# A change to a kernel

A Trainium2 kernel in Tile for eight cores. Each change is traced through the code before it is run; then its result is given, and at the end why.

## The inputs

From the reference program:

~~~python
kernel_name = 'mk_seq_postln_d1_jaxref_r4_2bd950'
~~~

The reference program's inputs, by name, type and shape, before any split over the cores:

~~~text
L0_attn_x: bfloat16 [2, 2048, 256]
L0_attn_time_decay: bfloat16 [256]
L0_attn_time_first: bfloat16 [256]
L0_attn_time_mix_k: bfloat16 [1, 1, 256]
L0_attn_time_mix_v: bfloat16 [1, 1, 256]
L0_attn_time_mix_r: bfloat16 [1, 1, 256]
L0_attn_Wk: bfloat16 [256, 256]
L0_attn_Wv: bfloat16 [256, 256]
L0_attn_Wr: bfloat16 [256, 256]
L0_attn_Wo: bfloat16 [256, 256]
L0_ffn_W1: bfloat16 [8, 256, 1024]
L0_ffn_b1: bfloat16 [8, 1024]
L0_ffn_W2: bfloat16 [8, 1024, 256]
L0_ffn_b2: bfloat16 [8, 256]
L0_ffn_Wg: bfloat16 [256, 8]
L0_ffn_bg: bfloat16 [8]
~~~

## The kernel

This version passes the check below.

~~~python
import numpy as np
import concourse.bass as bass
from concourse import mybir
from concourse.kernels.custom_comms.operand import get_peer_info
from concourse.libnrt import ArmIdentity
BF = mybir.dt.bfloat16
FP = mybir.dt.float32
HF = mybir.dt.float16
I32 = mybir.dt.int32
U32 = mybir.dt.uint32
ALU = mybir.AluOpType
ACT = mybir.ActivationFunctionType
ENG = mybir.EngineType
X = mybir.AxisListType.X
P = 128
T = 512
NT = 4
C = 256
E = 8
F = 1024
NEG = -1.0e30
FLOOR = -1.0e20
WARM = 7
ORDER = [0, 2, 4, 6, 1, 3, 5, 7]
def input_shard_spec():
    return {}
def _rank_table():
    tab = np.zeros((8, 32), np.float32)
    for r in range(8):
        b, q = divmod(r, 4)
        tab[r, 0] = 0.0 if q == 0 else 1.0
        for s in range(8):
            bs, qs = divmod(s, 4)
            if bs == b and qs < q:
                tab[r, 1 + s] = 512.0 * (q - 1 - qs)
                tab[r, 9 + s] = 0.0
            else:
                tab[r, 1 + s] = 0.0
                tab[r, 9 + s] = NEG
    return tab
def _to_rank0(arm):
    by_logical = {ArmIdentity(k, n=128).logical: ArmIdentity(k, n=128).pa for k in range(128)}
    rank = arm.logical % 8
    return rank, get_peer_info(arm.pa, by_logical[arm.logical - rank])
def kernel(tc, ins, outs):
    nc = tc.nc
    out = outs[0][:, :, :].flatten_outer_dims()
    x = ins["L0_attn_x"][:, :, :].flatten_outer_dims()
    tab = nc.inline_tensor(_rank_table(), name="rank_table")
    with (
        tc.sbuf_pool(name="const", bufs=1) as cp,
        tc.sbuf_pool(name="rot", bufs=2) as rp,
        tc.psum_pool(name="ps", bufs=2) as pp,
        tc.manual_schedule(),
    ):
        _body(tc, nc, ins, out, x, tab, cp, rp, pp)
def _body(tc, nc, ins, out, x, tab, cp, rp, pp):
    V, S, G, PE, Q = nc.vector, nc.scalar, nc.gpsimd, nc.tensor, nc.sync
    groups = [list(range(8))]
    def bank(tag, shape, dt=FP, bufs=2):
        return pp.tile(shape, dt, tag=tag, bufs=bufs, name="bank_" + tag)
    def sb(name, shape, dt=FP, tag=None):
        return cp.tile(shape, dt, name=name, tag=tag or name)
    xs = sb("xs", [P, NT, C], BF)
    prow = sb("prow", [6, P], BF)
    prow2 = sb("prow2", [6, P], BF)
    rt = sb("rt", [P, 32])
    wsb = {n: sb("w" + n, [P, 2, C], BF) for n in ("Wk", "Wv", "Wr", "Wo")}
    pid = Q.partition_id()
    S.preload_act_table_set("exp_and_others")
    for n in ("k", "v", "r", "o"):
        S.dma_start(wsb["W" + n][:], ins["L0_attn_W" + n][:, :].rearrange("(o p) c -> p o c", p=P))
    idf = sb("idf", [P, P])
    G.memset(idf[:], 0.0)
    G.affine_select(out=idf[:], in_=idf[:], compare_op=ALU.not_equal, fill=1.0, base=0, pattern=[[-1, P]], channel_multiplier=1)
    for j, n in enumerate(("k", "v", "r")):
        G.dma_start(prow[2 * j : 2 * j + 2, :], ins["L0_attn_time_mix_" + n][:, :, :].flatten().rearrange("(o p) -> o p", p=P))
    G.dma_start(prow2[0:2, :], ins["L0_attn_time_decay"][:].rearrange("(o p) -> o p", p=P))
    G.dma_start(prow2[2:4, :], ins["L0_attn_time_first"][:].rearrange("(o p) -> o p", p=P))
    Q.dma_start(xs[:], x[bass.ds(pid * T, T), :].rearrange("(i p) c -> p i c", p=P))
    Q.dma_start(prow2[4:6, :], x[bass.ds((pid * T + 4095) % 4096, 1), :].rearrange("a (o p) -> (a o) p", p=P))
    Q.dma_start(rt[:], tab[bass.ds(pid, 1), :].partition_broadcast(P))
    wg = sb("wg", [P, 2, E], BF)
    Q.dma_start(wg[:], ins["L0_ffn_Wg"][:, :].rearrange("(o p) e -> p o e", p=P))
    bgr = sb("bgr", [1, E], BF)
    Q.dma_start(bgr[:], ins["L0_ffn_bg"][:].unsqueeze(0))
    brow = sb("brow", [80, P], BF)
    Q.dma_start(brow[0:64, :], ins["L0_ffn_b1"][:, :].rearrange("e (f p) -> (e f) p", p=P))
    Q.dma_start(brow[64:80, :], ins["L0_ffn_b2"][:, :].rearrange("e (f p) -> (e f) p", p=P))
    w1, w2 = {}, {}
    for e in ORDER:
        w1[e] = sb(f"w1_{e}", [P, 2, F], BF)
        w2[e] = sb(f"w2_{e}", [P, 8, C], BF)
    def load_expert(e):
        Q.dma_start(w1[e][:], ins["L0_ffn_W1"][e, :, :].rearrange("(o p) f -> p o f", p=P))
        Q.dma_start(w2[e][:], ins["L0_ffn_W2"][e, :, :].rearrange("(o p) d -> p o d", p=P))
    load_expert(ORDER[0])
    load_expert(ORDER[1])
    wz = sb("wz", [P, T], BF)
    V.memset(wz[:], 0.0)
    idb = sb("idb", [P, P], BF)
    V.tensor_copy(idb[:], idf[:])
    nidb = sb("nidb", [P, P], BF)
    V.tensor_scalar_mul(nidb[:], idf[:], -1.0)
    ones = sb("ones", [P, P], BF)
    V.memset(ones[:], 1.0)
    eps = sb("eps", [P, 1])
    V.memset(eps[:], 1.0e-5)
    iot = sb("iot", [P, 1024], HF)
    G.iota(iot[:], pattern=[[1, 1024]], base=1, channel_multiplier=0, allow_small_or_imprecise_dtypes=True)
    utri = sb("utri", [P, P], BF)
    G.memset(utri[:], 1.0)
    G.affine_select(out=utri[:], in_=utri[:], compare_op=ALU.is_gt, fill=0.0, base=0, pattern=[[1, P]], channel_multiplier=-1)
    tokid = sb("tokid", [P, NT])
    G.iota(tokid[:], pattern=[[128, NT]], base=1, channel_multiplier=1, allow_small_or_imprecise_dtypes=True)
    iota8 = sb("iota8", [P, E])
    G.iota(iota8[:], pattern=[[1, E]], base=0, channel_multiplier=0, allow_small_or_imprecise_dtypes=True)
    every = [sb(f"every{i}", [P, 7, C], BF) for i in range(NT)]
    xr = sb("xr", [P, 2, C + E], BF)
    zr = sb("zr", [P, 2, C + E], BF)
    G.memset(xr[:], 0.0)
    for ct in range(2):
        G.tensor_copy(xr[:, ct, ct * P : (ct + 1) * P], idb[:])
    G.tensor_copy(xr[:, :, C : C + E], wg[:])
    sta = sb("sta", [48, P])
    str_ = sb("str_", [6, P])
    cc = tc.collective(replica_groups=groups, shared_outs=[sta[:]], sems=1)
    c1 = cc.__enter__()
    warm = bank("k", [P, T])
    for _ in range(WARM):
        PE.matmul(warm[:], lhsT=wz[:, 0:P], rhs=wz[:], start=True, stop=True)
    wA, wB, wps = {}, {}, {}
    def w_transpose(n, tag):
        wps[n] = [bank(tag, [P, C], BF) for ct in range(2)]
        for ct in range(2):
            for dt in range(2):
                PE.transpose(wps[n][ct][:, dt * P : (dt + 1) * P], wsb[n][:, dt, ct * P : (ct + 1) * P], idb[:])
        if n != "Wo":
            wA[n] = sb("wA" + n, [P, 2, C], BF)
            wB[n] = sb("wB" + n, [P, 2, C], BF)
    par = sb("par", [P, 6])
    om = sb("om", [P, 6])
    def w_mix(n, dve=(1,)):
        j = "kvr".index(n[1])
        for ct in range(2):
            m = 2 * j + ct
            for w, f in ((wA[n], par), (wB[n], om)):
                if ct in dve:
                    V.tensor_scalar_mul(w[:, ct, :], wps[n][ct][:], f[:, m : m + 1])
                else:
                    S.activation(w[:, ct, :], wps[n][ct][:], ACT.Copy, scale=f[:, m : m + 1])
    w_transpose("Wk", "m")
    pt = bank("a", [P, 6], BF)
    PE.transpose(pt[:], prow[:], idb[0:6, 0:6])
    V.tensor_copy(par[:], pt[:])
    V.tensor_scalar(om[:], par[:], -1.0, 1.0, ALU.mult, ALU.add)
    w_mix("Wk")
    xT = sb("xT", [P, 2, T + 2], BF)
    xps = []
    for ct in range(2):
        ps = bank("e", [P, T], BF)
        for i in range(NT):
            PE.transpose(ps[:, i * P : (i + 1) * P], xs[:, i, ct * P : (ct + 1) * P], idb[:])
        xps.append(ps)
    V.tensor_copy(xT[:, 0, 1 : T + 1], xps[0][:])
    S.copy(xT[:, 1, 1 : T + 1], xps[1][:])
    pt2 = bank("a", [P, 6], BF)
    PE.transpose(pt2[:], prow2[:], idb[0:6, 0:6])
    par2 = sb("par2", [P, 6])
    V.tensor_copy(par2[:], pt2[:])
    V.tensor_scalar_mul(xT[:, :, 0], par2[:, 4:6], rt[:, 0:1])
    wdec = sb("wdec", [P, 2])
    S.activation(wdec[:], par2[:, 0:2], ACT.Exp)
    V.tensor_scalar_mul(wdec[:], wdec[:], -1.0)
    wend = sb("wend", [P, 2])
    V.tensor_scalar_mul(wend[:], wdec[:], float(T))
    ramp = [sb(f"ramp{ct}", [P, T], tag=f"ramp{ct}") for ct in range(2)]
    S.activation(ramp[0][:], iot[:, 0:T], ACT.Copy, scale=wdec[:, 0:1])
    w_transpose("Wv", "m")
    w_mix("Wv")
    S.activation(ramp[1][:], iot[:, 0:T], ACT.Copy, scale=wdec[:, 1:2])
    u = par2[:, 2:4]
    ucl = sb("ucl", [P, 2])
    V.tensor_scalar(ucl[:], u, -1.0, 40.0, ALU.mult, ALU.add)
    cw = sb("cw", [P, 2, E])
    oo = sb("oo", [P, 2, E + 1])
    V.memset(oo[:, :, E : E + 1], FLOOR)
    for ct in range(2):
        V.scalar_tensor_tensor(cw[:, ct, :], rt[:, 1:9], wdec[:, ct : ct + 1], rt[:, 9:17], ALU.mult, ALU.add)
    def project(n, dt, tag, stop=True):
        ps = bank(tag, [P, T])
        ds = slice(dt * P, (dt + 1) * P)
        for ct in range(2):
            PE.matmul(ps[:], lhsT=wA[n][:, ct, ds], rhs=xT[:, ct, 1 : T + 1], start=ct == 0, stop=False)
            PE.matmul(ps[:], lhsT=wB[n][:, ct, ds], rhs=xT[:, ct, 0:T], start=False, stop=stop and ct == 1)
        return ps
    kps = [project("Wk", 0, "k"), project("Wk", 1, "k")]
    vps = [project("Wv", 0, "a")]
    w_transpose("Wr", "m")
    vps.append(project("Wv", 1, "a"))
    st = sb("st", [P, 2, 3])
    top = sb("top", [P, 2])
    no = sb("no", [P, 2])
    g = [sb(f"g{ct}", [P, T], tag=f"g{ct}") for ct in range(2)]
    ge = [sb(f"ge{ct}", [P, T], BF, tag=f"ge{ct}") for ct in range(2)]
    gv = sb("gv", [P, T], BF)
    v = [sb(f"v{ct}", [P, T], BF) for ct in range(2)]
    for ct in range(2):
        V.tensor_tensor_reduce(g[ct][:], kps[ct][:], ramp[ct][:], 1.0, NEG, ALU.subtract, ALU.max, top[:, ct : ct + 1])
        V.tensor_scalar_mul(no[:, ct : ct + 1], top[:, ct : ct + 1], -1.0)
    V.tensor_tensor(st[:, :, 0], top[:], wend[:], ALU.add)
    for ct in range(2):
        S.activation(ge[ct][:], g[ct][:], ACT.Exp, bias=no[:, ct : ct + 1], accum_out=st[:, ct, 1:2])
        S.copy(v[ct][:], vps[ct][:])
    w_mix("Wr")
    for ct in range(2):
        V.scalar_tensor_tensor(gv[:], ge[ct][:], 1.0, v[ct][:], ALU.mult, ALU.mult, accum_out=st[:, ct, 2:3])
    kbs = [project("Wk", 0, "a", stop=False)]
    stp = bank("m", [6, P])
    PE.transpose(stp[:], st[:].rearrange("p a b -> p (a b)"), idf[:])
    V.tensor_copy(str_[:], stp[:])
    inc = c1.remote_dma_broadcast_einops(sta[:], str_[:], remote_sem=c1.sems[0], repeat="R q c -> S (R q) c")
    c1.wait_inc(c1.sems[0], inc, acquire=[sta[:]])
    cc.__exit__(None, None, None)
    yst = [sb(f"yst{j}", [P, 2, T], BF) for j in range(2)]
    oL = [sb(f"oL{ct}", [P, T]) for ct in range(2)]
    th = []
    for ct in range(2):
        V.tensor_tensor_scan(oL[ct][:], wdec[:, ct : ct + 1].to_broadcast([P, T]), kps[ct][:], NEG, ALU.add, ALU.max)
    for ct in range(2):
        rps = project("Wr", ct, "m")
        t_ = sb(f"th{ct}", [P, T], BF)
        S.activation(t_[:], rps[:], ACT.Tanh, scale=0.5)
        G.tensor_scalar(t_[:], t_[:], 1.0, 1.0, ALU.add, ALU.mult)
        th.append(t_)
    kes = [project("Wk", 0, "e", stop=False)]
    S.preload_act_table_set("natural_log_exp_and_others")
    mark = sb("mark", [1, 8])
    Q.dma_start(mark[:], sta[0:1, 0:8])
    for e in ORDER[2:]:
        load_expert(e)
    sp = bank("m", [P, 48])
    PE.transpose(sp[:], sta[:], idf[0:48, 0:48])
    spv = sp[:].rearrange("p (r c k) -> p c r k", r=8, c=2)
    wps["Wo"] = bank("m", [P, 2, C], BF)
    for ct in range(2):
        for dt in range(2):
            PE.transpose(wps["Wo"][:, ct, dt * P : (dt + 1) * P], wsb["Wo"][:, dt, ct * P : (ct + 1) * P], idb[:])
    kbs.append(project("Wk", 1, "a", stop=False))
    ob = sb("ob", [P, 2, T + 2], BF)
    V.tensor_tensor(oo[:, :, 0:E], cw[:], spv[:, :, :, 0], ALU.add)
    V.reduce_max(ob[:, :, 0], oo[:], axis=X)
    for ct in range(2):
        V.scalar_tensor_tensor(ob[:, ct, 1 : T + 1], ramp[ct][:], ob[:, ct, 0:1], oL[ct][:], ALU.add, ALU.max)
        if ct == 0:
            V.tensor_tensor(oo[:], oo[:], ob[:, :, 0:1].to_broadcast([P, 2, E + 1]), ALU.subtract)
            S.activation(oo[:], oo[:], ACT.Exp)
            S.activation(zr[:, :, 0:C], wps["Wo"][:], ACT.Copy, scale=0.5)
    pq = sb("pq", [P, 2, 2, E])
    for k in range(2):
        V.tensor_tensor(pq[:, k, :, :], oo[:, :, 0:E], spv[:, :, :, 1 + k], ALU.mult)
    pq0 = sb("pq0", [P, 2, 2])
    V.reduce_sum(pq0[:], pq[:], axis=X)
    a2p = []
    for ct in range(2):
        if ct == 1:
            kes.append(project("Wk", 1, "e", stop=False))
        cur, nxt = ob[:, ct, 0:T], ob[:, ct, 1 : T + 1]
        ap_ = bank("k", [P, T])
        PE.matmul(kbs[ct][:], lhsT=nidb[:], rhs=nxt, start=False, stop=True)
        PE.matmul(ap_[:], lhsT=idb[:], rhs=cur, start=True, stop=False)
        PE.matmul(ap_[:], lhsT=nidb[:], rhs=nxt, start=False, stop=True)
        PE.matmul(kes[ct][:], lhsT=nidb[:], rhs=cur, start=False, stop=True)
        a2p.append(ap_)
    a2 = [sb(f"a2{ct}", [P, T], tag=f"g{ct}") for ct in range(2)]
    b2 = [sb(f"b2{ct}", [P, T], BF) for ct in range(2)]
    ee = [sb(f"ee{ct}", [P, T], BF, tag=f"ge{ct}") for ct in range(2)]
    bv = [sb(f"bv{ct}", [P, T], BF) for ct in range(2)]
    ev = [sb(f"ev{ct}", [P, T], BF) for ct in range(2)]
    qp = [sb(f"qp{ct}", [P, 2, T + 2], BF) for ct in range(2)]
    den = [sb(f"den{ct}", [P, T], BF) for ct in range(2)]
    lden = [sb(f"lden{ct}", [P, T], tag=f"ramp{ct}") for ct in range(2)]
    rec = [sb(f"rec{ct}", [P, T], BF) for ct in range(2)]
    thr = [sb(f"thr{ct}", [P, T], BF) for ct in range(2)]
    num = [sb(f"num{ct}", [P, T], BF) for ct in range(2)]
    z = [sb(f"z{ct}", [P, T], BF) for ct in range(2)]
    def scan(ct, k, add):
        V.tensor_tensor_scan(qp[ct][:, k, 1 : T + 1], a2[ct][:], add[:], pq0[:, k, ct : ct + 1], ALU.mult, ALU.add)
    for ct in range(2):
        G.tensor_copy(qp[ct][:, :, 0], pq0[:, :, ct])
        S.activation(b2[ct][:], kbs[ct][:], ACT.Exp)
        S.activation(a2[ct][:], a2p[ct][:], ACT.Exp, bias=wdec[:, ct : ct + 1])
        V.tensor_scalar(kes[ct][:, 0:1], kes[ct][:, 0:1], ucl[:, ct : ct + 1], None, ALU.min)
        S.activation(ee[ct][:], kes[ct][:], ACT.Exp, bias=u[:, ct : ct + 1])
        if ct == 0:
            wot = sb("wot", [P, 2, C], BF)
            S.activation(wot[:], wsb["Wo"][:], ACT.Copy, scale=0.5)
            V.tensor_tensor(bv[0][:], b2[0][:], v[0][:], ALU.mult)
            scan(0, 0, b2[0])
            V.tensor_scalar_min(ee[0][:], ee[0][:], 1.0e18)
            G.tensor_tensor(ev[0][:], ee[0][:], v[0][:], ALU.mult)
            V.tensor_tensor(den[0][:], qp[0][:, 0, 0:T], ee[0][:], ALU.add)
            scan(0, 1, bv[0])
    G.tensor_tensor(bv[1][:], b2[1][:], v[1][:], ALU.mult)
    S.activation(lden[0][:], den[0][:], ACT.Ln)
    S.activation(rec[0][:], lden[0][:], ACT.Exp, scale=-1.0)
    G.tensor_tensor(thr[0][:], th[0][:], rec[0][:], ALU.mult)
    scan(1, 0, b2[1])
    V.tensor_scalar_min(ee[1][:], ee[1][:], 1.0e18)
    V.tensor_tensor(den[1][:], qp[1][:, 0, 0:T], ee[1][:], ALU.add)
    S.activation(lden[1][:], den[1][:], ACT.Ln)
    S.activation(rec[1][:], lden[1][:], ACT.Exp, scale=-1.0)
    G.tensor_tensor(thr[1][:], th[1][:], rec[1][:], ALU.mult)
    V.tensor_tensor(ev[1][:], ee[1][:], v[1][:], ALU.mult)
    scan(1, 1, bv[1])
    V.tensor_tensor(num[0][:], qp[0][:, 1, 0:T], ev[0][:], ALU.add)
    V.tensor_tensor(z[0][:], num[0][:], thr[0][:], ALU.mult)
    V.tensor_tensor(num[1][:], qp[1][:, 1, 0:T], ev[1][:], ALU.add)
    V.tensor_tensor(z[1][:], num[1][:], thr[1][:], ALU.mult)
    wogp = bank("m", [P, 2, E])
    for ct in range(2):
        for dt in range(2):
            PE.matmul(wogp[:, ct, :], lhsT=wot[:, dt, ct * P : (ct + 1) * P], rhs=wg[:, dt, :], start=dt == 0, stop=dt == 1)
    S.copy(zr[:, :, C : C + E], wogp[:])
    gp = bank("m", [P, 2, E])
    for dt in range(2):
        PE.matmul(gp[:, 0, :], lhsT=ones[:], rhs=wg[:, dt, :], start=dt == 0, stop=dt == 1)
    PE.matmul(gp[:, 1, :], lhsT=ones[0:1, :], rhs=bgr[:], start=True, stop=True)
    gsb = sb("gsb", [P, 2, E])
    S.activation(gsb[:, 0, :], gp[:, 0, :], ACT.Copy, scale=-1.0)
    S.copy(gsb[:, 1, :], gp[:, 1, :])
    bt = bank("m", [P, 80], BF)
    PE.transpose(bt[:], brow[:], idb[0:80, 0:80])
    bias = sb("bias", [P, 80])
    S.copy(bias[:], bt[:])
    def warm(k, rhs=None):
        ps = bank("e", [P, T])
        for _ in range(k):
            PE.matmul(ps[:], lhsT=wz[:, 0:P], rhs=wz[:] if rhs is None else rhs, start=True, stop=True)
    x1 = sb("x1", [P, NT, C], BF)
    mv = sb("mv", [P, NT, 2])
    rstd = sb("rstd", [P, NT])
    nmr = sb("nmr", [P, NT])
    aps = []
    for i in range(NT):
        ps = bank("mk"[i % 2], [P, C + E])
        for ct in range(2):
            PE.matmul(ps[:], lhsT=xT[:, ct, 1 + i * P : 1 + (i + 1) * P], rhs=xr[:, ct, :], start=ct == 0, stop=False)
        aps.append(ps)
    for dt in range(2):
        if dt == 1:
            warm(2, z[0][:])
        for i in range(NT):
            PE.matmul(aps[i][:], lhsT=z[dt][:, i * P : (i + 1) * P], rhs=zr[:, dt, :], start=False, stop=dt == 1)
    warm(16)
    def bc_t(a, n=NT):
        return a.unsqueeze(2).to_broadcast([P, n, E])
    def bc_e(a, n=NT):
        return a.unsqueeze(1).to_broadcast([P, n, E])
    lg = sb("lg", [P, NT, E])
    tmp = sb("tmp", [P, NT, E])
    mx = sb("mx", [P, NT, E])
    ix = sb("ix", [P, NT, E], U32)
    for i in range(NT):
        bs = rp.tile([P, 6], FP, name="bs")
        V.bn_stats(bs[:], aps[i][:, 0:C])
        V.bn_aggr(mv[:, i, :], bs[:])
    S.activation(rstd[:], mv[:, :, 1], ACT.Ln, bias=eps[:])
    S.activation(rstd[:], rstd[:], ACT.Exp, scale=-0.5)
    for i in range(NT):
        V.scalar_tensor_tensor(lg[:, i, :], gsb[:, 0, :], mv[:, i, 0:1], aps[i][:, C : C + E], ALU.mult, ALU.add)
    V.scalar_tensor_tensor(nmr[:], mv[:, :, 0], -1.0, rstd[:], ALU.mult, ALU.mult)
    V.tensor_tensor(lg[:], lg[:], bc_t(rstd[:]), ALU.mult)
    V.tensor_tensor(lg[:], lg[:], bc_e(gsb[:, 1, :]), ALU.add)
    for i in range(NT):
        S.activation(x1[:, i, :], aps[i][:, 0:C], ACT.Identity, scale=rstd[:, i : i + 1], bias=nmr[:, i : i + 1])
    S.preload_act_table_set("gelu_and_others")
    for i in range(NT):
        V.max(mx[:, i, :], lg[:, i, :])
    for i in range(NT):
        V.max_index(ix[:, i, :], mx[:, i, :], lg[:, i, :])
    oh = sb("oh", [P, 2, NT, E])
    for k in range(2):
        V.tensor_tensor(oh[:, k, :, :], bc_e(iota8[:]), bc_t(ix[:, :, k]), ALU.is_equal)
    mask = sb("mask", [P, NT, E], BF)
    V.tensor_tensor(mask[:], oh[:, 0, :, :], oh[:, 1, :, :], ALU.add)
    cntp = bank("a", [P, E])
    for i in range(NT):
        PE.matmul(cntp[:], lhsT=ones[:], rhs=mask[:, i, :], start=i == 0, stop=i == NT - 1)
    posp = bank("a", [P, NT, E])
    for i in range(NT):
        for j in range(i):
            PE.matmul(posp[:, i, :], lhsT=ones[:], rhs=mask[:, j, :], start=j == 0, stop=False)
        PE.matmul(posp[:, i, :], lhsT=utri[:], rhs=mask[:, i, :], start=i == 0, stop=True)
    cnti = sb("cnti", [1, E], I32)
    V.tensor_scalar_max(cnti[:], cntp[0:1, :], 1.0)
    lpos = sb("lpos", [P, NT, E])
    V.scalar_tensor_tensor(lpos[:], posp[:], 1.0, mask[:], ALU.add, ALU.mult)
    ds_ = {}
    def one_hot(n):
        ds_[n] = d = rp.tile([P, NT, T], BF, name="d")
        for i in range(NT):
            V.tensor_scalar(d[:, i, :].shape_from_register(shp["dve", ORDER[n]]), iot[:, 0:T].shape_from_register(shp["dve", ORDER[n]]), lpos[:, i, ORDER[n] : ORDER[n] + 1], None, ALU.is_equal)
    skip = "a count of at most 512 tokens, clamped to 1 from below"
    _, cv = nc.values_load_multi_w_load_instructions(cnti[0:1, :], engines=[ENG.PE, ENG.Activation, ENG.DVE], min_val=1, max_val=512, skip_runtime_bounds_check_because=skip)
    shp = {}
    def shapes(n):
        e = ORDER[n]
        for eng, nm in ((PE, "pe"), (S, "act"), (V, "dve")):
            r_ = eng.shape_register(e)
            eng.move_shape([r_], [[(1, cv[e])]])
            shp[nm, e] = r_
    xgs = {}
    def gather(n, h):
        e = ORDER[n]
        if h == 0:
            xgs[n] = rp.tile([P, 2, T], BF, name="xg")
        ps = bank("m", [P, T])
        for i in range(NT):
            PE.matmul(ps[:].shape_from_register(shp["pe", e]), lhsT=x1[:, i, h * P : (h + 1) * P], rhs=ds_[n][:, i, :].shape_from_register(shp["pe", e]), start=i == 0, stop=i == NT - 1)
        if n == 0 and h == 1:
            S.activation(xgs[n][:, h, :].shape_from_register(shp["act", e]), ps[:].shape_from_register(shp["act", e]), ACT.Copy)
        else:
            V.tensor_copy(xgs[n][:, h, :].shape_from_register(shp["dve", e]), ps[:].shape_from_register(shp["dve", e]))
    shapes(0)
    one_hot(0)
    gather(0, 0)
    gather(0, 1)
    for n in range(1, E):
        shapes(n)
    one_hot(1)
    cnts = sb("cnts", [P, E])
    incl = sb("incl", [P, E])
    sto = sb("sto", [P, E])
    sti = sb("sti", [1, E], I32)
    gpos = sb("gpos", [P, NT, E])
    gk = sb("gk", [P, 2, NT])
    wk = sb("wk", [P, 2, NT])
    tw = sb("tw", [P, 2, NT, 2], HF)
    by_order = dict(two=2)
    V.tensor_copy(cnts[:].rearrange("p (two a) -> p two a", **by_order), cntp[:].rearrange("p (a two) -> p two a", **by_order))
    V.tensor_tensor_scan(incl[:], ones[:, 0:E], cnts[:], 0.0, ALU.mult, ALU.add)
    V.tensor_tensor(sto[:].rearrange("p (a two) -> p two a", **by_order), incl[:].rearrange("p (two a) -> p two a", **by_order), cnts[:].rearrange("p (two a) -> p two a", **by_order), ALU.subtract)
    V.tensor_copy(sti[:], sto[0:1, :])
    skip = "a prefix sum of the 1024 choices"
    _, sv = nc.values_load_multi_w_load_instructions(sti[0:1, :], engines=[ENG.Pool], min_val=0, max_val=1024, skip_runtime_bounds_check_because=skip)
    _, svl = nc.values_load_multi_w_load_instructions(sti[0:1, 7:8], engines=[ENG.DVE], min_val=0, max_val=1024, skip_runtime_bounds_check_because=skip)
    dg = [sb(f"dg{k}", [P, NT, 1024], HF) for k in range(2)]
    tws = sb("tws", [P, 8, 2])
    dT = sb("dT", [P, 8, T], BF)
    def slots_a():
        V.tensor_tensor(gpos[:], lpos[:], bc_e(sto[:]), ALU.add)
        for k in range(2):
            V.tensor_tensor(tmp[:], gpos[:], oh[:, k, :, :], ALU.mult)
            V.reduce_sum(gk[:, k, :], tmp[:], axis=X)
        V.tensor_tensor(wk[:, 1, :], mx[:, :, 1], mx[:, :, 0], ALU.subtract)
        S.activation(wk[:, 1, :], wk[:, 1, :], ACT.Tanh, scale=0.5)
        V.tensor_scalar(wk[:, 0, :], wk[:, 1, :], -0.5, 0.5, ALU.mult, ALU.add)
        V.tensor_scalar(wk[:, 1, :], wk[:, 1, :], 0.5, 0.5, ALU.mult, ALU.add)
        for k in range(2):
            V.tensor_copy(tw[:, k, :, 0], tokid[:])
            V.tensor_copy(tw[:, k, :, 1], wk[:, k, :])
    def slots_b(k, i):
        V.tensor_scalar(dg[k][:, i, :], iot[:], gk[:, k, i : i + 1], None, ALU.is_equal)
    def slots_c():
        twp = bank("m", [P, 8, 2])
        for b in range(8):
            for k in range(2):
                for i in range(NT):
                    PE.matmul(twp[:, b, :], lhsT=dg[k][:, i, b * P : (b + 1) * P], rhs=tw[:, k, i, :], start=k == 0 and i == 0, stop=k == 1 and i == NT - 1)
        V.tensor_copy(tws[:], twp[:])
    def slots_d(b):
        V.tensor_scalar(dT[:, b, :], iot[:, 0:T], tws[:, b, 0:1], tws[:, b, 1:2], ALU.is_equal, ALU.mult)
    extra = {n: [] for n in range(E)}
    extra[0] = [slots_a]
    for j in range(8):
        extra[1 + j // 3].append(lambda j=j: slots_b(j // 4, j % 4))
    extra[4] = [slots_c, lambda: slots_d(0), lambda: slots_d(1)]
    for b in range(2, 8):
        extra[5 + (b - 2) // 3].append(lambda b=b: slots_d(b))
    for t_ in (*yst, *every):
        G.memset(t_[:], 0.0)
    ys = sb("ys", [P, 2, 1024 + T], BF)
    cc = tc.collective(replica_groups=groups, shared_outs=[t[:] for t in every], sems=NT)
    c2 = cc.__enter__()
    yp, a = {}, {}
    def mm1(n, f):
        e = ORDER[n]
        if f == 0:
            yp[n] = [bank("ae"[n % 2], [P, T]) for h in range(2)]
        hp = bank("kkm"[(8 * n + f) % 3], [P, T])
        for h in range(2):
            PE.matmul(hp[:].shape_from_register(shp["pe", e]), lhsT=w1[e][:, h, f * P : (f + 1) * P], rhs=xgs[n][:, h, :].shape_from_register(shp["pe", e]), start=h == 0, stop=h == 1)
        a[n, f] = t_ = rp.tile([P, T], BF, tag="a", bufs=6, name="a")
        S.activation(t_[:].shape_from_register(shp["act", e]), hp[:].shape_from_register(shp["act", e]), ACT.Gelu if e % 2 == 0 else ACT.Silu, bias=bias[:, e * 8 + f : e * 8 + f + 1])
    def mm2(n, f):
        e = ORDER[n]
        for h in range(2):
            PE.matmul(yp[n][h][:].shape_from_register(shp["pe", e]), lhsT=w2[e][:, f, h * P : (h + 1) * P], rhs=a[n, f][:].shape_from_register(shp["pe", e]), start=f == 0, stop=f == 7)
        if f == 7:
            yt_ = yst[n % 2]
            for h in range(2):
                V.tensor_scalar(yt_[:, h, :].shape_from_register(shp["dve", e]), yp[n][h][:].shape_from_register(shp["dve", e]), bias[:, 64 + 2 * e + h : 65 + 2 * e + h], None, ALU.add)
            if n < E - 1:
                G.tensor_copy(ys[:, :, bass.ds(sv[e], T)], yt_[:])
            else:
                V.tensor_copy(ys[:, :, bass.ds(svl[0], T)], yt_[:])
    LAG = 2
    for s in range(8 * E + LAG):
        n, f = divmod(s, 8)
        if n < E:
            mm1(n, f)
        if s >= LAG:
            mm2(*divmod(s - LAG, 8))
        if n < E - 1 and f in (3, 5):
            gather(n + 1, f // 4)
        if n < E - 2 and f == 2:
            one_hot(n + 2)
        if n < E and f in (4, 6, 7) and extra[n]:
            extra[n].pop(0)()
    def warm_end(k):
        ps = bank("k", [P, T])
        for _ in range(k):
            PE.matmul(ps[:], lhsT=wz[:, 0:P], rhs=wz[:], start=True, stop=True)
    warm_end(5)
    yt = sb("yt", [P, 8, C], BF)
    for b in range(8):
        ps = bank("ke"[b % 2], [P, C], BF)
        for h in range(2):
            PE.transpose(ps[:, h * P : (h + 1) * P], ys[:, h, b * P : (b + 1) * P], idb[:])
        (V.tensor_copy if b % 2 == 0 else S.copy)(yt[:, b, :], ps[:])
    S.preload_act_table_set("natural_log_exp_and_others")
    mine = [sb(f"mine{i}", [P, C], BF) for i in range(NT)]
    mv2 = sb("mv2", [P, NT, 2])
    rs2 = sb("rs2", [P, NT])
    pso = []
    for i in range(NT):
        ps = bank("ma"[i % 2], [P, C])
        PE.matmul(ps[:], lhsT=idb[:], rhs=x1[:, i, :], start=True, stop=False)
        for b in range(8):
            PE.matmul(ps[:], lhsT=dT[:, b, i * P : (i + 1) * P], rhs=yt[:, b, :], start=False, stop=b == 7)
        pso.append(ps)
    def finish(i):
        V.tensor_scalar(mine[i][:], pso[i][:], mv2[:, i, 0:1], rs2[:, i : i + 1], ALU.subtract, ALU.mult)
        Q.dma_start(out[i * P : (i + 1) * P, :], mine[i][:])
        for arm in tc.SwitchCoreId([ENG.Pool], n=128):
            rank, to = _to_rank0(arm)
            if rank:
                c2.remote_dma(every[i][:, rank - 1, :], mine[i][:], remote_sem=c2.sems[i], pid=to.peer_pid, routing_id=to.peer_routing_id, dma_engine_mask=to.peer_dma_mask)
            else:
                if i == 0:
                    c2.wait_entry_barrier(synchronizes=[])
                c2.wait_inc(c2.sems[i], 3 * 16 + 4 * 8, acquire=[every[i][:]])
    for i in range(NT):
        bs = rp.tile([P, 6], FP, name="bs")
        V.bn_stats(bs[:], pso[i][:])
        V.bn_aggr(mv2[:, i, :], bs[:])
        S.activation(rs2[:, i : i + 1], mv2[:, i, 1:2], ACT.Ln, bias=eps[:])
        S.activation(rs2[:, i : i + 1], rs2[:, i : i + 1], ACT.Exp, scale=-0.5)
        if i:
            finish(i - 1)
    finish(NT - 1)
    for i in range(NT):
        Q.dma_start(out[T:, :].rearrange("(r t) c -> t r c", t=T)[i * P : (i + 1) * P, :, :], every[i][:])
    cc.__exit__(None, None, None)
~~~

## The check

Each version is built for the chip and then run in the instruction-level simulator with its race detector on. The run must end, and the outputs must be finite and agree with the reference within bounds. A version can fail by a data race, a semaphore race, a deadlock, NaN or inf, wrong values, a read of memory that it has not written, or a refusal by the build. The simulator fills memory that was never written with NaN and refuses most reads of bytes that still belong to an earlier tile. Tile gives a tile its slot at its first write; tiles of one tag take their slots in the order in which the code first writes them, while other ready work may be reordered; a deadlock over slots is found when the kernel is built.

## Change 1, to the kernel above

~~~diff
--- before.py
+++ after.py
@@ -302,21 +302,6 @@
             V.tensor_tensor(den[0][:], qp[0][:, 0, 0:T], ee[0][:], ALU.add)
             scan(0, 1, bv[0])
     G.tensor_tensor(bv[1][:], b2[1][:], v[1][:], ALU.mult)
-    S.activation(lden[0][:], den[0][:], ACT.Ln)
-    S.activation(rec[0][:], lden[0][:], ACT.Exp, scale=-1.0)
-    G.tensor_tensor(thr[0][:], th[0][:], rec[0][:], ALU.mult)
-    scan(1, 0, b2[1])
-    V.tensor_scalar_min(ee[1][:], ee[1][:], 1.0e18)
-    V.tensor_tensor(den[1][:], qp[1][:, 0, 0:T], ee[1][:], ALU.add)
-    S.activation(lden[1][:], den[1][:], ACT.Ln)
-    S.activation(rec[1][:], lden[1][:], ACT.Exp, scale=-1.0)
-    G.tensor_tensor(thr[1][:], th[1][:], rec[1][:], ALU.mult)
-    V.tensor_tensor(ev[1][:], ee[1][:], v[1][:], ALU.mult)
-    scan(1, 1, bv[1])
-    V.tensor_tensor(num[0][:], qp[0][:, 1, 0:T], ev[0][:], ALU.add)
-    V.tensor_tensor(z[0][:], num[0][:], thr[0][:], ALU.mult)
-    V.tensor_tensor(num[1][:], qp[1][:, 1, 0:T], ev[1][:], ALU.add)
-    V.tensor_tensor(z[1][:], num[1][:], thr[1][:], ALU.mult)
     wogp = bank("m", [P, 2, E])
     for ct in range(2):
         for dt in range(2):
@@ -337,22 +322,38 @@
         ps = bank("e", [P, T])
         for _ in range(k):
             PE.matmul(ps[:], lhsT=wz[:, 0:P], rhs=wz[:] if rhs is None else rhs, start=True, stop=True)
+    aps = []
+    for i in range(NT):
+        ps = bank("mk"[i % 2], [P, C + E])
+        for ct in range(2):
+            PE.matmul(ps[:], lhsT=xT[:, ct, 1 + i * P : 1 + (i + 1) * P], rhs=xr[:, ct, :], start=ct == 0, stop=False)
+        aps.append(ps)
+    warm(7)
+    S.activation(lden[0][:], den[0][:], ACT.Ln)
+    S.activation(rec[0][:], lden[0][:], ACT.Exp, scale=-1.0)
+    scan(1, 0, b2[1])
+    V.tensor_scalar_min(ee[1][:], ee[1][:], 1.0e18)
+    V.tensor_tensor(den[1][:], qp[1][:, 0, 0:T], ee[1][:], ALU.add)
+    S.activation(lden[1][:], den[1][:], ACT.Ln)
+    S.activation(rec[1][:], lden[1][:], ACT.Exp, scale=-1.0)
+    G.tensor_tensor(num[0][:], qp[0][:, 1, 0:T], ev[0][:], ALU.add)
+    G.tensor_tensor(ev[1][:], ee[1][:], v[1][:], ALU.mult)
+    G.tensor_tensor(thr[0][:], th[0][:], rec[0][:], ALU.mult)
+    scan(1, 1, bv[1])
+    V.tensor_tensor(num[1][:], qp[1][:, 1, 0:T], ev[1][:], ALU.add)
+    V.tensor_tensor(thr[1][:], th[1][:], rec[1][:], ALU.mult)
+    V.tensor_tensor(z[1][:], num[1][:], thr[1][:], ALU.mult)
+    V.tensor_tensor(z[0][:], num[0][:], thr[0][:], ALU.mult)
+    for t_ in (*yst, *every):
+        G.memset(t_[:], 0.0)
     x1 = sb("x1", [P, NT, C], BF)
     mv = sb("mv", [P, NT, 2])
     rstd = sb("rstd", [P, NT])
     nmr = sb("nmr", [P, NT])
-    aps = []
-    for i in range(NT):
-        ps = bank("mk"[i % 2], [P, C + E])
-        for ct in range(2):
-            PE.matmul(ps[:], lhsT=xT[:, ct, 1 + i * P : 1 + (i + 1) * P], rhs=xr[:, ct, :], start=ct == 0, stop=False)
-        aps.append(ps)
-    for dt in range(2):
-        if dt == 1:
-            warm(2, z[0][:])
+    for dt in (1, 0):
         for i in range(NT):
-            PE.matmul(aps[i][:], lhsT=z[dt][:, i * P : (i + 1) * P], rhs=zr[:, dt, :], start=False, stop=dt == 1)
-    warm(16)
+            PE.matmul(aps[i][:], lhsT=z[dt][:, i * P : (i + 1) * P], rhs=zr[:, dt, :], start=False, stop=dt == 0)
+    warm(14)
     def bc_t(a, n=NT):
         return a.unsqueeze(2).to_broadcast([P, n, E])
     def bc_e(a, n=NT):
@@ -361,10 +362,11 @@
     tmp = sb("tmp", [P, NT, E])
     mx = sb("mx", [P, NT, E])
     ix = sb("ix", [P, NT, E], U32)
-    for i in range(NT):
-        bs = rp.tile([P, 6], FP, name="bs")
-        V.bn_stats(bs[:], aps[i][:, 0:C])
-        V.bn_aggr(mv[:, i, :], bs[:])
+    bst = sb("bst", [P, NT, 6])
+    for i in range(NT):
+        V.bn_stats(bst[:, i, :], aps[i][:, 0:C])
+    for i in range(NT):
+        V.bn_aggr(mv[:, i, :], bst[:, i, :])
     S.activation(rstd[:], mv[:, :, 1], ACT.Ln, bias=eps[:])
     S.activation(rstd[:], rstd[:], ACT.Exp, scale=-0.5)
     for i in range(NT):
@@ -392,6 +394,7 @@
         for j in range(i):
             PE.matmul(posp[:, i, :], lhsT=ones[:], rhs=mask[:, j, :], start=j == 0, stop=False)
         PE.matmul(posp[:, i, :], lhsT=utri[:], rhs=mask[:, i, :], start=i == 0, stop=True)
+    warm(3)
     cnti = sb("cnti", [1, E], I32)
     V.tensor_scalar_max(cnti[:], cntp[0:1, :], 1.0)
     lpos = sb("lpos", [P, NT, E])
@@ -426,8 +429,8 @@
     one_hot(0)
     gather(0, 0)
     gather(0, 1)
-    for n in range(1, E):
-        shapes(n)
+    warm(2)
+    shapes(1)
     one_hot(1)
     cnts = sb("cnts", [P, E])
     incl = sb("incl", [P, E])
@@ -453,6 +456,7 @@
         for k in range(2):
             V.tensor_tensor(tmp[:], gpos[:], oh[:, k, :, :], ALU.mult)
             V.reduce_sum(gk[:, k, :], tmp[:], axis=X)
+    def slots_w():
         V.tensor_tensor(wk[:, 1, :], mx[:, :, 1], mx[:, :, 0], ALU.subtract)
         S.activation(wk[:, 1, :], wk[:, 1, :], ACT.Tanh, scale=0.5)
         V.tensor_scalar(wk[:, 0, :], wk[:, 1, :], -0.5, 0.5, ALU.mult, ALU.add)
@@ -472,14 +476,12 @@
     def slots_d(b):
         V.tensor_scalar(dT[:, b, :], iot[:, 0:T], tws[:, b, 0:1], tws[:, b, 1:2], ALU.is_equal, ALU.mult)
     extra = {n: [] for n in range(E)}
-    extra[0] = [slots_a]
+    extra[0] = [slots_w, slots_a]
     for j in range(8):
         extra[1 + j // 3].append(lambda j=j: slots_b(j // 4, j % 4))
-    extra[4] = [slots_c, lambda: slots_d(0), lambda: slots_d(1)]
-    for b in range(2, 8):
-        extra[5 + (b - 2) // 3].append(lambda b=b: slots_d(b))
-    for t_ in (*yst, *every):
-        G.memset(t_[:], 0.0)
+    for b in range(8):
+        extra[4 + (b + 1) // 3].append(lambda b=b: slots_d(b))
+    extra[4].insert(0, lambda: None)
     ys = sb("ys", [P, 2, 1024 + T], BF)
     cc = tc.collective(replica_groups=groups, shared_outs=[t[:] for t in every], sems=NT)
     c2 = cc.__enter__()
@@ -512,11 +514,14 @@
             mm1(n, f)
         if s >= LAG:
             mm2(*divmod(s - LAG, 8))
-        if n < E - 1 and f in (3, 5):
+        if n < E - 1 and f in (2, 4):
             gather(n + 1, f // 4)
-        if n < E - 2 and f == 2:
+        if n < E - 2 and f == 5:
+            shapes(n + 2)
             one_hot(n + 2)
-        if n < E and f in (4, 6, 7) and extra[n]:
+        if s == 8 * 4 + 2:
+            slots_c()
+        if n < E and f in (0, 6, 7) and extra[n]:
             extra[n].pop(0)()
     def warm_end(k):
         ps = bank("k", [P, T])
~~~

### Trace

1. Hunks, in order.
 - (a) The block from `lden[0]` to `z[1]` leaves its old place.
 - (b) The `aps` matmuls with `xr` move up (tags "m", "k"), then `warm(7)` (tag "e"), then the block. `num[0]` and `ev[1]` now run on G, and `thr[1]` on V. The memsets of `yst` and `every` move here.
 - (c) The `z` matmuls run `dt` 1 then 0, and `stop` moves to `dt == 0`. `warm(16)` becomes `warm(14)`.
 - (d) `bst`, a const tile `[P, NT, 6]`, replaces four `bs` tiles here.
 - (e) `warm(3)` and `warm(2)` are added.
 - (f) Only `shapes(1)` stays ahead; `shapes(n + 2)` enters the loop.
 - (g) `slots_a` is split into `slots_w` and `slots_a`; `extra` is refilled.
 - (h) Loop times: `gather` at f 2 and 4, `one_hot` at f 5, `slots_c` at s = 34, pops at f 0, 6, 7.

2. Do the moved reads have writers? `lden[0]` needs `den[0]`, written in the `ct == 0` branch. `scan(1, 0, b2[1])` needs `a2[1]`, `b2[1]` and `pq0`, all from the loop above. `num[0]` needs `scan(0, 1, bv[0])` and `ev[0]`; column 0 of `qp` comes from `G.tensor_copy(qp[ct][:, :, 0], pq0[:, :, ct])`. `ev[1]` follows the `tensor_scalar_min` on `ee[1]`. `thr` and `num` precede both `z` lines. Every operand has an earlier writer under its own name.

3. Are the engine changes legal? `num[0]`, `ev[1]` and `thr[0]` on G read `qp`, `ev`, `ee`, `v`, `th`, `rec`, all `sb` tiles in SBUF, so the Trainium skill's ban on GpSimd with PSUM is not met. `thr[1]` on V has two SBUF inputs that both start at partition 0, so the different-quadrant hang does not apply.

4. Can G, V and S wait in a ring? G goes `bv[1]`, `num[0]`, `ev[1]`, `thr[0]`, memsets. V goes `scan(1,0)`, min, `den[1]`, `scan(1,1)`, `num[1]`, `thr[1]`, `z[1]`, `z[0]`.
 - G `ev[1]` waits on the V min, which waits on S `ee[1]`, issued earlier.
 - G `thr[0]` waits on S `rec[0]`, which needs only `den[0]`.
 - V `num[1]` waits on G `ev[1]`; V `z[0]` waits on G `thr[0]`.
 - S `lden[1]` waits on V `den[1]`.

 Every edge points to an instruction that is earlier in the code, so no ring forms.

5. Do the banks allow the early `aps`? Tag "m", two slots, goes `sp`, `Wo`, `wogp`, `gp`, `bt`, `aps[0]`, `aps[2]`. `aps[0]` takes the slot of `gp`, freed by the two `gsb` copies; `aps[2]` takes that of `bt`, freed by `S.copy(bias[:], bt[:])`. Both frees sit on S ahead of `lden[0]`. Tag "k" gives `aps[1]` and `aps[3]` the slots of the `a2p` tiles, read by the `a2` activations. Tag "e": `warm(7)` replaces `kes[0]`, `warm(14)` replaces `kes[1]`, whose last readers are the `ee` activations; `warm(3)` and `warm(2)` replace the first two warm tiles. `yp[1]` then takes "e". PE alone writes the warm tiles, and nothing reads them.

6. Does the accumulation survive the new order? Each of the four `aps` tiles has its own bank. The first matmul with `start=ct == 0` clears that bank's bits, and the next adds with `start=False`. `warm(7)` clears bits in an "e" bank only. By the Trainium skill's PSUM page, a clear stays within the 2 KiB bank of its output. Then `dt` 1 adds, `dt` 0 adds and ends with `stop=dt == 0`. The sum is the same but for rounding order. `zr` is written in columns 0:256 and 256:264 before these reads.

7. `bst` costs 4·6·4 = 96 bytes per partition. The declared tiles are summed because the total is high.
 - Through `wsb`: 6,784. Through `brow`: 7,600. With `w1` and `w2`: 73,136.
 - Through `every`: 91,620. Through `str_`: 94,756. Through `v`: 116,540.
 - Through `ob`: 128,868. Through `z`: 149,508. Through `tw`: 154,372.
 - With `dg`, `tws`, `dT`, `ys`, `yt`, `mine`, `mv2`, `rs2`: 191,348.
 - Rotating: `d` 8,192, `xg` 4,096, `a` 6,144, `bs` 48, giving 209,828.

 Adding 96 makes 209,924, against about 208 KiB = 212,992. Around 3,000 bytes remain before the padding of small tiles, which should cost several hundred. It fits unless something unprinted takes the rest.

8. Is `bst` fully written? `bn_stats` fills i = 0..3, then `bn_aggr` reads each. The later `bs` tiles in the final loop still have their own declaration.

9. Does a shape register arrive before use?
 - First trip, n = 0: `gather(1, 0)` at f 2 uses `shp["pe", ORDER[1]]`, set by `shapes(1)`; at f 5 `shapes(2)` precedes `one_hot(2)`.
 - Middle, n = 3: `gather(4, ·)` uses what was set at n = 2, f 5; f 5 sets 5.
 - Last, n = 5: f 5 sets 7, used by `gather(7, ·)` at n = 6 and `mm1(7, ·)` after that.

 Registers are indexed by `e`, distinct for each expert, so a late `move_shape` overwrites none in use. `cv` stays unchanged.

10. Do the rotating slots follow? `one_hot(n + 2)` takes the slot of `ds_[n]`, last read by `gather(n, 1)` at n − 1, f 4. `gather(n + 1, 0)` at f 2 has `2 // 4 = 0` and allocates `xg`, replacing that of n − 1, whose `mm1` reads ended at f 7 of n − 1. At f 4, `4 // 4 = 1`. Both halves are produced before `mm1(n + 1, 0)`.

11. The refilled `extra`, popped by hand:
 - n = 0: `slots_w` at f 0, `slots_a` at f 6, nothing at f 7.
 - n = 1: j 0, 1, 2. n = 2: j 3, 4, 5. n = 3: j 6, 7. `gk` exists before j 0.
 - n = 4: the empty lambda at f 0, `slots_d(0)` at f 6, `slots_d(1)` at f 7. `(b + 1) // 3` is 0 for b 0, 1.
 - n = 5: b 2, 3, 4. n = 6: b 5, 6, 7.

 All eight `dT` blocks are written, each after `slots_c` at s = 34 (n 4, f 2). `slots_c` reads `dg`, complete at n 3, and `tw`, written in `slots_w`, which keeps the copies.

12. Could `slots_c` stall tag "m"? Around s = 34, "m" goes to hp(32) since 32 % 3 = 2, then `gather(5, 0)`, `twp`, hp(35). `twp` waits for the activation of hp(32); hp(35) waits for the V copy of `gather(5, 0)`, which is queued before the `tws` copy. Both releases come earlier in the code.

13. Does the Tanh in `slots_w` at n 0, f 0 stall? S runs the activation of `mm1(0, 0)` first, which needs only `xgs[0]`; V's subtraction before Tanh waits on `mx`. No later work is needed.

14. Can a peer's write to `every` precede its memset? The memsets stay before `c2 = cc.__enter__()` on G, now further ahead; entry, sends and waits are untouched. `yst` has no earlier user, and the first `V.tensor_scalar` on it comes after.

15. Weighing. No hazard survived. The riskiest new access is the late shape register at n = 5, f 5, closed by `shapes(n + 2)` directly before `one_hot(n + 2)`. The thin SBUF margin in step 7 is the remaining doubt. The forecast is that the version passes.

Verdict before the run: it passes the check (chance of passing: 89 in 100).

### Result

The version passed the check.

## Why change 1 passed

A near version read memory that it had not written, or went out of bounds:

~~~text
concourse.bass_interp.WorkerFailure: Worker process crashed during simulation: 1 (exit code 1), 2 (exit code 1), 3 (exit code 1), 4 (exit code 1), 5 (exit code 1), 6 (exit code 1), 7 (exit code 1), 8 (exit code 1)
Worker 1 raised RuntimeError: Attempt to read data for sbuf tensor tws_700 (id: 141) accessed memory that's uninitialized
(The other workers' errors are in this exception's `raised`, and on stderr.)
~~~

From that version to this one:

~~~diff
--- before.py
+++ after.py
@@ -482,4 +482,5 @@
     for b in range(8):
         extra[4 + (b + 1) // 3].append(lambda b=b: slots_d(b))
+    extra[4].insert(0, lambda: None)
     ys = sb("ys", [P, 2, 1024 + T], BF)
     cc = tc.collective(replica_groups=groups, shared_outs=[t[:] for t in every], sems=NT)
~~~

The easiest place to break is the first read of `tws`. `slots_c` is its only writer, through `V.tensor_copy(tws[:], twp[:])`, and it now runs at a fixed time: `if s == 8 * 4 + 2:`, which is n = 4, f = 2. Its readers, `slots_d(b)`, come off `extra` by position, at `f in (0, 6, 7)`.

For n = 4 the list holds `slots_d(0)` and `slots_d(1)`, since `(b + 1) // 3` is 0 for b = 0 and 1. The first pop is at s = 32, two trips before `slots_c`. `extra[4].insert(0, lambda: None)` gives that pop an empty call, so `slots_d(0)` runs at s = 38 and `slots_d(1)` at s = 39. The other six blocks follow at n = 5 and 6.

The near version lacks only that line. There `slots_d(0)` is issued at s = 32, and its read finds no earlier write of `tws` to depend on. The message names that tile: `tws_700` "accessed memory that's uninitialized". The rule, that unwritten memory may as a rule not be read, comes from the check and the message.

In the kernel before the change, `extra[4] = [slots_c, lambda: slots_d(0), lambda: slots_d(1)]` kept the writer and its first two readers in one list, in order; the other six readers stood in the lists of n = 5 and 6.

On a chip. No chip run of this version is shown, and a pass in the simulator leaves that open.

The trace in hindsight. The forecast was right. Step 11 decided it: it popped the lists by hand, put the empty lambda at n = 4, f 0, and placed every `dT` block after `slots_c` at s = 34. Step 15 ranked the shape register as riskiest instead.

Step 1: "Only `shapes(1)` stays ahead" is false; `shapes(0)` stays ahead too. Step 2: "all from the loop above" is false for `pq0`, which `V.reduce_sum(pq0[:], pq[:], axis=X)` writes before that loop. Step 13: "which needs only `xgs[0]`" is false; `mm1(0, 0)` also reads `w1[e]`, and its activation reads `bias`.

The sums of step 7 recount to 209,924 bytes, about 2,900 under about 212,800; the pass settles that the tiles fit.

To carry over. When a producer leaves an ordered work list for a fixed loop step while its consumers stay in the list, pop the list by hand and check that the first consumer comes after that step.
